# A change to a kernel

A Trainium2 kernel in Tile. Each change is traced through the code before it is run; then its result is given, and at the end why.

## The inputs

From the reference program:

~~~python
kernel_name = 'mk_hybrid_d2_jaxref_r8_9a4760'
~~~

The reference program's inputs, by name, type and shape:

~~~text
L0_attn_a_x: float32 [2, 512, 512]
L0_attn_a_Wq_d: float32 [512, 12]
L0_attn_a_bq_d: float32 [12]
L0_attn_a_W_qk: float32 [12, 128]
L0_attn_a_b_qk: float32 [128]
L0_attn_a_Wkv_d: float32 [512, 4]
L0_attn_a_bkv_d: float32 [4]
L0_attn_a_Wv_u: float32 [4, 512]
L0_attn_a_bv_u: float32 [512]
L0_attn_a_Wo: float32 [512, 512]
L0_attn_a_bo: float32 [512]
L0_attn_b_Wq: float32 [4096, 512]
L0_attn_b_Wkr: float32 [512, 512]
L0_attn_b_Wdk: float32 [512, 512]
L0_attn_b_Wupk: float32 [512, 512]
L0_attn_b_Wupv: float32 [1024, 512]
L0_attn_b_Wo: float32 [512, 4096]
L0_ffn_weight: float32 [512, 512]
L0_ffn_bias: float32 [512]
L0_ffn_lora_A: float32 [3, 16, 512]
L0_ffn_lora_B: float32 [3, 512, 16]
L0_ffn_lora_start_indices: int32 [4]
L1_attn_a_wq_a: float32 [192, 512]
L1_attn_a_q_norm_w: float32 [192]
L1_attn_a_wq_b: float32 [6144, 192]
L1_attn_a_wkv_a: float32 [128, 512]
L1_attn_a_kv_norm_w: float32 [64]
L1_attn_a_wkv_b: float32 [8192, 64]
L1_attn_a_wo: float32 [512, 4096]
L1_attn_b_qkv_w: float32 [512, 1536]
L1_attn_b_qkv_b: float32 [1536]
L1_attn_b_out_w: float32 [512, 512]
L1_attn_b_out_b: float32 [512]
L1_ffn_W_base: float32 [512, 512]
L1_ffn_b_base: float32 [512]
L1_ffn_W_router: float32 [8, 512]
L1_ffn_A: float32 [8, 16, 512]
L1_ffn_B: float32 [8, 512, 16]
~~~

## The kernel

This version passes the check below. Parts that the changes do not touch are left out, as marked.

~~~python
from contextlib import ExitStack
import numpy as np
import concourse.bass as bass
import concourse.tile as tile
from concourse import mybir
from concourse._compat import with_exitstack
from concourse.masks import make_identity
F32 = mybir.dt.float32
I32 = mybir.dt.int32
AF = mybir.ActivationFunctionType
ALU = mybir.AluOpType
AX = mybir.AxisListType
B, S, D = 2, 512, 512
P = 128
NT = S // P
KC = D // P
NTILES = B * NT
H = 32
class Block:
    def __init__(self, ctx, tc, x, out):
# ... lines 21 to 23 left out
        pool = lambda name, bufs, **kw: ctx.enter_context(tc.tile_pool(name=name, bufs=bufs, **kw))
        self.const = pool("const", 1)
        self.w = pool("w", 2)
        self.work = pool("work", 2)
        self.small = pool("small", 6)
        self.psum = pool("psum", 2, space=bass.MemoryType.PSUM)
        self.turns = 0
        self.x = []
        for t in range(NTILES):
            xt = self.const.tile([P, D], F32, tag=f"x{t}", name=f"x{t}")
            nc.sync.dma_start(out=xt, in_=x[t])
            self.x.append(xt)
        self.xT = [
            self.const.tile([P, KC, S], F32, tag=f"xT{b}", name=f"xT{b}") for b in range(B)
        ]
        self.ident = self.const.tile([P, P], F32, tag="ident", name="ident")
# ... lines 40 to 54 stand in the diff
        return t
    def load_row(self, src, width, tag, parts=P, dtype=F32):
        t = self.w.tile([parts, width], dtype, tag=tag, name=tag, bufs=1)
        self.nc.sync.dma_start(out=t, in_=src.broadcast_to([parts, width]))
        return t
    def bank(self, tag, bufs):
        return self.psum.tile([P, 512], F32, tag=tag, name=tag, bufs=bufs)
    def proj(self):
        return self.bank("pj", 2)
    def tr(self):
        return self.bank("tp", 2)
    def sc(self):
        return self.bank("sc", 3)
    def av(self):
        return self.bank("av", 1)
    def turn(self):
        self.turns = (self.turns + 1) % 8
        tag, bufs = (
            ("sc", 3), ("pj", 2), ("tp", 2), ("sc", 3), ("pj", 2), ("tp", 2), ("sc", 3), ("av", 1)
        )[self.turns]
        return self.bank(tag, bufs)
    def sm(self, width, tag):
        return self.small.tile([P, width], F32, tag=tag, name=tag)
    def chain(self, out, pairs):
        for i, (lhsT, rhs) in enumerate(pairs):
            self.nc.tensor.matmul(out, lhsT, rhs, start=(i == 0), stop=(i == len(pairs) - 1))
    def layernorm(self, t):
        nc = self.nc
        stats = self.sm(6, "ln_stats")
        nc.vector.bn_stats(stats, self.x[t])
        mv = self.sm(2, "ln_mv")
        nc.vector.bn_aggr(mv, stats)
        rstd = self.inv_sqrt(mv[:, 1:2], 1.0, 1e-5)
        xn = self.work.tile([P, D], F32, tag="xn", name="xn")
        nc.vector.tensor_scalar(xn, self.x[t], mv[:, 0:1], rstd, ALU.subtract, ALU.mult)
        tp = self.tr()
        for c in range(KC):
            nc.tensor.transpose(tp[:, bass.ts(c, P)], xn[:, bass.ts(c, P)], self.ident)
        nc.scalar.copy(
            self.xT[t // NT][:, :, bass.ts(t % NT, P)], tp.rearrange("p (c q) -> p c q", c=KC)
        )
    def inv_sqrt(self, v, scale, eps):
        ve = self.sm(1, "ve")
        self.nc.vector.tensor_scalar(ve, v, scale, eps, ALU.mult, ALU.add)
        r = self.sm(1, "rstd")
        self.nc.gpsimd.tensor_tensor(r, ve, self.mhalf, ALU.pow)
        return r
    def layernorm_all(self):
        for t in range(NTILES):
            self.layernorm(t)
    def add_bias(self, bias):
        for t in range(NTILES):
# ... lines 107 to 123 stand in the diff
            row = probs[:, qt, :kv]
            nc.scalar.activation(row, ps[:, :kv], AF.Exp, bias=nmax, scale=1.0, accum_out=total)
            inv = self.sm(1, "inv")
# ... lines 127 to 137 stand in the diff
                    tp[:, bass.ts(qt, P)], probs[:, qt, bass.ts(kc, P)], self.ident
                )
# ... lines 140 to 152 stand in the diff
        due = []
        for u in range(-1, n + 1):
            pieces = [due.pop(0)] if due else []
            for j in range(NT):
                for m, (kind, g) in enumerate(
                    ((0, 0), (1, 1), (0, 2), (1, 3), (0, 1), (1, 0), (0, 3), (1, 2))
                    if j
                    else ((0, 0), (0, 1), (0, 2), (0, 3), (1, 0), (1, 1), (1, 2), (1, 3))
                ):
                    if kind == 0 and u + 1 < n:
                        score(u + 1, j, g)
                    if kind == 1 and 0 <= u < n:
                        transposed(u, j, g)
                if pieces and j < 3:
                    of, done = pieces[0]
                    if done < len(after):
                        after[done](of)
                        pieces[0] = (of, done + 1)
            for of, done in pieces:
                for f in after[done:]:
                    f(of)
            if 0 <= u < n:
                values(u)
                due.append((u, 0))
            if u + 1 < n:
                maxima(u + 1)
    @staticmethod
    def run_units(units):
        prev, hook = None, None
        for front, back, after in units:
            state = front()
            if hook:
                hook()
            hook = None
            if prev:
                prev[0](prev[1])
                hook = prev[2]
            prev = (back, state, after)
        if hook:
            hook()
        prev[0](prev[1])
        if prev[2]:
            prev[2]()
def attn_latent_small(k, a):
    nc, tc = k.nc, k.tc
    with ExitStack() as ctx:
        lp = ctx.enter_context(tc.tile_pool(name="a", bufs=2))
        one = lambda shape, tag: lp.tile(shape, F32, tag=tag, name=tag, bufs=1)
# ... lines 201 to 210 left out
        wo = k.load(a["a_wo"], [P, KC, D], "w8", 5)
        bo = k.load_row(a["a_bo"], D, "bias")
        spare = 4
        nm = []
# ... lines 215 to 218 left out
        keys, qs, vals = [], [], []
        def prepare(b):
# ... lines 221 to 233 left out
            for t in range(8):
                g = t % 4
                rows = slice(32 * g, 32 * g + 32)
# ... lines 237 to 267 left out
        ps = k.proj()
# ... lines 269 to 273 left out
        ps = k.proj()
# ... lines 275 to 279 left out
        qm, probs, sums, ctxs = {}, {}, {}, {}
        rows = [slice(32 * g, 32 * g + 32) for g in range(4)]
        def score(u, qt, g):
            b, half, i = quartets[u]
            ps = k.turn()
            nc.tensor.matmul(
                ps,
                qs[b][rows[g], 4 * half + i, bass.ts(qt, P)],
                keys[b][rows[g]],
                start=True,
                stop=True,
            )
            at = 32 * g + spare
            nc.vector.tensor_reduce(
                nm[u % 2][:, qt, at : at + 1], ps, AX.X, ALU.max, negate=True
            )
        def maxima(u):
            b, half, i = quartets[u]
            tp = k.turn()
            for qt in range(NT):
                nc.tensor.transpose(tp[:, bass.ts(qt, P)], nm[u % 2][:, qt], k.ident)
            t = lp.tile([P, S], F32, tag="qm", name="qm")
            nc.vector.tensor_tensor(t, tp, qs[b][:, 4 * half + i], ALU.add)
            qm[u] = t
        def transposed(u, kc, g):
            b, half, i = quartets[u]
            if (u, kc) not in probs:
                tag, bufs = (("probs", 2), ("pT", 2), ("w8", 5))[(4 * u + kc) % 3]
                pool = k.w if tag == "w8" else k.work
                probs[u, kc] = pool.tile([P, 4, S], F32, tag=tag, name="pt", bufs=bufs)
            ps = k.turn()
            nc.tensor.matmul(
                ps, keys[b][rows[g], bass.ts(kc, P)], qm[u][rows[g]], start=True, stop=True
            )
            nc.scalar.activation(probs[u, kc][:, g], ps, AF.Exp)
        def values(u):
            b, half, i = quartets[u]
            acc = k.turn()
            for kc in range(NT):
                pt = probs.pop((u, kc))
                for g in range(4):
                    nc.tensor.matmul(
                        acc[rows[g]],
                        vals[b][:, kc, i],
                        pt[:, g],
                        start=(kc == 0),
                        stop=(kc == NT - 1),
                    )
            if i == 0:
                sums[b, half] = one([P, S], "raw")
                nc.scalar.copy(sums[b, half], acc)
            else:
                nc.vector.tensor_tensor(sums[b, half], acc, sums[b, half], ALU.add)
        def divide(u):
            b, half, i = quartets[u]
            if i < 3:
                return
            raw = sums[b, half]
            tp = k.turn()
            for qt in range(NT):
                nc.tensor.transpose(tp[:, bass.ts(qt, P)], raw[:, bass.ts(qt, P)], k.ident)
            part = tp.rearrange("p (n s) -> p n s", s=32)[:, :, 0:20].rearrange(
                "p n (i e) -> p n i e", e=5
            )
            inv = k.small.tile([P, 16, 4], F32, tag="inv_all", name="inv_all")
            nc.vector.reciprocal(inv, part[:, :, :, 4])
            if half == 0:
                ctxs[b] = one([P, 2, 16, 4, 4], "ctx")
            nc.vector.tensor_tensor(
                ctxs[b][:, half],
                part[:, :, :, 0:4],
                inv.unsqueeze(3).broadcast_to([P, 16, 4, 4]),
                ALU.mult,
            )
# ... lines 354 to 361 left out
        def project(u):
# ... lines 363 to 366 left out
            tp = k.turn()
            for t in range(NT):
                nc.tensor.transpose(tp[:, bass.ts(t, P)], flat[:, t], k.ident)
            ctxT = one([P, S], "ctxT")
# ... lines 371 to 375 left out
        with tc.manual_schedule(engines={mybir.EngineType.PE}):
# ... lines 377 to 379 left out
def ffn_lora(k, a):
    nc, tc = k.nc, k.tc
    with ExitStack() as ctx:
        lp = ctx.enter_context(tc.tile_pool(name="f0", bufs=2))
# ... lines 384 to 388 left out
        rows = k.load(a["c_lora"], [48, 3], "c_lora", 1)
# ... lines 390 to 392 left out
        for b in range(B):
# ... lines 394 to 396 left out
            both = lp.tile([48, 2], F32, tag="both", name="both")
# ... lines 398 to 415 left out
def attn_gqa(k, a):
    nc, tc = k.nc, k.tc
    G, J = 8, 4
    with ExitStack() as ctx:
        lp = ctx.enter_context(tc.tile_pool(name="b", bufs=2))
        one = lambda shape, tag: lp.tile(shape, F32, tag=tag, name=tag, bufs=1)
        wdk = k.load(a["b_wdk"], [P, KC, D], "w8", 5)
        tables = {}
# ... lines 424 to 426 left out
        def load(g):
            return dict(
                wq=k.load(a["b_wq"][g], [P, KC, J * P], "w8", 5),
                wo=k.load(a["b_wo"][g], [P, J, D], "w8", 5),
                wkr=k.load(a["b_wkr"][g], [P, KC, P], "w3", 6),
                wupk=k.load(a["b_wupk"][g], [P, KC, P], "w3", 6),
                wupv=k.load(a["b_wupv"][g], [P, KC, P], "w3", 6),
            )
# ... lines 435 to 444 left out
        def rope(ps, kind, out):
            cos, sin = tables["cos" + kind], tables["sin" + kind]
            t1 = lp.tile([P, S], F32, tag="t1", name="t1")
            t2 = lp.tile([P, S], F32, tag="t2", name="t2")
            nc.vector.tensor_tensor(t1, ps, cos, ALU.mult)
            nc.vector.tensor_tensor(t2[0:64], ps[64:128], sin[64:128], ALU.mult)
            nc.vector.tensor_tensor(t2[64:128], ps[0:64], sin[0:64], ALU.mult)
            nc.gpsimd.tensor_tensor(out, t1, t2, ALU.add)
        def prepare(w):
            kT, v = [], []
            for b in range(B):
                ps = k.proj()
                k.chain(
                    ps,
                    [(w["wkr"][:, c], k.xT[b][:, c]) for c in range(KC)]
                    + [(w["wupk"][:, c], ckvT[b][:, c]) for c in range(KC)],
                )
                kt = lp.tile([P, S], F32, tag=f"kT{b}", name=f"kT{b}")
                rope(ps, "k", kt)
                kT.append(kt)
                ps = k.proj()
                for t in range(NT):
                    k.chain(
                        ps[:, bass.ts(t, P)],
                        [(ckvT[b][:, c, bass.ts(t, P)], w["wupv"][:, c]) for c in range(KC)],
                    )
                vt = lp.tile([P, NT, P], F32, tag=f"v{b}", name=f"v{b}")
                nc.scalar.copy(vt.rearrange("p t d -> p (t d)"), ps)
                v.append(vt)
            return kT, v
        ctxs = {}
        def unit(w, kT, v, g, b, j):
            def front():
                ps = k.proj()
# ... lines 479 to 490 stand in the diff
                    ps = k.proj()
                    k.chain(ps, [(ctxs[b][:, i, bass.ts(t, P)], w["wo"][:, i]) for i in range(J)])
                    k.add_to_x(b * NT + t, ps)
            return front, back, after if j == J - 1 else None
        def units():
            nonlocal w
            for g in range(G):
                now = w
                if g + 1 < G:
                    w = load(g + 1)
                kT, v = prepare(now)
                for b in range(B):
                    for j in range(J):
                        yield unit(now, kT, v, g, b, j)
        k.run_units(units())
def attn_mla(k, a):
    nc, tc = k.nc, k.tc
    G, J = 8, 4
    QL, KL = 192, 64
    scale = float(1.0 / np.sqrt(np.float32(192)))
    with ExitStack() as ctx:
        lp = ctx.enter_context(tc.tile_pool(name="m", bufs=2))
        one = lambda shape, tag: lp.tile(shape, F32, tag=tag, name=tag, bufs=1)
        wa = k.load(a["m_wa"], [P, KC, QL + KL + 64], "w8", 5)
        nw = k.load_row(a["m_nw"], QL + KL, "m_nw")
        cosq, sinq = one([P, S], "cosq"), one([P, S], "sinq")
        nc.sync.dma_start(out=cosq[64:128], in_=a["c_m_cosq"])
        nc.sync.dma_start(out=sinq[64:128], in_=a["c_m_sinq"])
        cosk, sink = one([P, NT, 32], "cosk"), one([P, NT, 32], "sink")
        nc.sync.dma_start(out=cosk, in_=a["c_m_cosk"])
        nc.sync.dma_start(out=sink, in_=a["c_m_sink"])
        def load(g):
            w = dict(
                qn=k.load(a["m_wqn"][g], [P, J, QL], "w3", 6),
                wk=k.load(a["m_wk"][g], [P, J, KL], "w3", 6),
                wv=k.load(a["m_wv"][g], [P, J, KL], "w3", 6),
                wo=k.load(a["m_wo"][g], [P, J, D], "w8", 5),
                q0=lp.tile([P, J, P], F32, tag="q0", name="q0"),
                q1=lp.tile([64, J, P], F32, tag="q1", name="q1"),
            )
            nc.sync.dma_start(out=w["q0"][:, :, 64:128], in_=a["m_wpe0"][g])
            nc.sync.dma_start(out=w["q1"][:, :, 64:128], in_=a["m_wpe1"][g])
            return w
# ... lines 534 to 537 left out
        kT = [one([P, S], f"kT{b}") for b in range(B)]
        vals = [one([P, NT, KL], f"vals{b}") for b in range(B)]
        for t in range(NTILES):
            b, tt = divmod(t, NT)
# ... lines 542 to 556 left out
            t1 = lp.tile([P, 4, 32], F32, tag="kr", name="kr")
# ... lines 558 to 563 left out
            tp = k.tr()
# ... lines 565 to 570 left out
        def prepare(w):
# ... lines 572 to 576 left out
            nc.vector.tensor_copy(
                w["q0"][:, :, 0:KL], ps[:, : J * KL].rearrange("p (j c) -> p j c", j=J)
            )
            ps = k.proj()
            for j in range(J):
                nc.tensor.matmul(
                    ps[:64, bass.ts(j, KL)], w["qn"][:, j, P:QL], w["wk"][:, j], start=True, stop=True
# ... lines 584 to 588 left out
            for pair in range(J // 2):
                ps = k.proj()
                for e in range(2):
                    j = 2 * pair + e
                    nc.tensor.matmul(
                        ps[64 * e : 64 * e + 64], w["wv"][:, j], w["wo"][:, j], start=True, stop=True
                    )
                nc.scalar.copy(m[:, pair], ps)
            return m
        accs, ctxs = {}, {}
        def unit(w, m, b, j):
            pair, e = divmod(j, 2)
            def front():
                ps = k.proj()
                k.chain(ps, [(w["q0"][:, j], lat0[b]), (w["q1"][:, j], lat1[b])])
                q = lp.tile([P, S], F32, tag="q", name="q")
                t1 = lp.tile([P, S], F32, tag="t1", name="t1")
                t2 = lp.tile([P, S], F32, tag="t2", name="t2")
                nc.scalar.mul(q[0:64], ps[0:64], scale)
                pe = slice(64, 128)
                nc.vector.tensor_tensor(t1[pe], ps[pe], cosq[pe], ALU.mult)
# ... lines 610 to 624 stand in the diff
                for t in range(NT):
                    ps = k.proj()
                    k.chain(ps, [(ctxs[b][:, i, bass.ts(t, P)], m[:, i]) for i in range(J // 2)])
                    k.add_to_x(b * NT + t, ps)
            return front, back, after if j == J - 1 else None
        def units():
            nonlocal w
            for g in range(G):
                now = w
                if g + 1 < G:
                    w = load(g + 1)
                m = prepare(now)
                for b in range(B):
                    for j in range(J):
                        yield unit(now, m, b, j)
        k.run_units(units())
def ffn_moe(k, a, last=False):
    nc, tc = k.nc, k.tc
    E, R = 8, 16
    with ExitStack() as ctx:
        lp = ctx.enter_context(tc.tile_pool(name="f1", bufs=3))
        w = k.load(a["f1_w"], [P, KC, D], "w8", 5)
        war = k.load(a["f1_ar"], [P, KC, E * R + E], "w3", 6)
        wb = k.load(a["f1_b"], [P, D], "w3", 6)
# ... lines 649 to 652 left out
        def best(p, name):
            top = k.sm(1, name)
            nc.vector.tensor_reduce(top, p, AX.X, ALU.max)
            cand = lp.tile([P, E], F32, tag="cand", name="cand")
            nc.vector.scalar_tensor_tensor(cand, p, top, order, ALU.is_equal, ALU.mult)
            first = k.sm(1, "first")
# ... lines 659 to 662 left out
        def front(t):
# ... lines 664 to 675 left out
            both = k.sm(1, "both")
            nc.vector.tensor_tensor(both, p1, p2, ALU.add)
            inv = k.sm(1, "inv")
            nc.vector.reciprocal(inv, both)
            c1 = lp.tile([P, E], F32, tag="c1", name="c1")
            nc.vector.tensor_scalar(c1, hot1, p1, None, ALU.mult)
            c2 = lp.tile([P, E], F32, tag="c2", name="c2")
            nc.vector.scalar_tensor_tensor(c2, hot2, p2, c1, ALU.mult, ALU.add)
            comb = lp.tile([P, E], F32, tag="comb", name="comb")
            nc.vector.tensor_scalar(comb, c2, inv, 2.0, ALU.mult, ALU.mult)
            hw = lp.tile([P, E, R], F32, tag="hw", name="hw")
            nc.vector.tensor_tensor(
                hw,
                ps[:, : E * R].rearrange("p (e r) -> p e r", e=E),
                comb.unsqueeze(2).broadcast_to([P, E, R]),
                ALU.mult,
            )
            return hw
        def back(t, hw):
            b, cols = t // NT, bass.ts(t % NT, P)
            tp = k.tr()
            nc.tensor.transpose(tp[:, :P], hw.rearrange("p e r -> p (e r)"), k.ident)
            hT = lp.tile([P, P], F32, tag="hT", name="hT")
            nc.scalar.copy(hT, tp[:, :P])
            ps = k.sc()
            k.chain(ps, [(k.xT[b][:, c, cols], w[:, c]) for c in range(KC)] + [(hT, wb)])
            k.add_to_x(t, ps)
            if last:
                nc.sync.dma_start(out=k.out[t], in_=k.x[t])
        prev = None
        for t in range(NTILES):
            hw = front(t)
            if prev is not None:
# ... lines 709 to 718 stand in the diff
        wq = k.load(a["h_wq"], [P, KC, D], "w8", 5)
        wk = k.load(a["h_wk"], [P, KC, D], "w8", 5)
        wv = k.load(a["h_wv"], [P, KC, D], "w8", 5)
        wo = k.load(a["h_wo"], [P, T, D], "w8", 5)
        bq = k.load(a["h_bq"], [P, T], "h_bq", 1)
        bk = k.load(a["h_bk"], [P, T], "h_bk", 1)
# ... lines 725 to 811 stand in the diff
    attn_latent_small(k, a)
    ffn_lora(k, a)
# ... lines 814 to 821 stand in the diff
def _constants():
    p = np.arange(P)
    f = np.float32
    c = {}
    c["c_own"] = (
        np.arange(H)[None, None, :] == (np.arange(KC)[None, :, None] * 8 + p[:, None, None] // 16)
# ... lines 828 to 834 stand in the diff
            turn[m + 8, m] = -1.0
        else:
            turn[m - 8, m] = 1.0
    c["c_turn"] = turn
    pos = np.arange(S, dtype=f)
    inv = (1.0 / 10000.0 ** (np.arange(0, 128, 2, dtype=f) / f(128))).astype(f)
    ang = np.outer(pos, inv).astype(f)
    cos = np.concatenate([np.cos(ang), np.cos(ang)], -1).T
    sin = np.concatenate([np.sin(ang), -np.sin(ang)], -1).T
    scale = f(1.0) / np.sqrt(f(128))
    rot = (np.arange(64) < 32)[:, None]
    rot = np.concatenate([rot, rot])
    c["c_b_cosq"], c["c_b_sinq"] = cos * scale, sin * scale
    c["c_b_cosk"], c["c_b_sink"] = np.where(rot, cos, f(1)), np.where(rot, sin, f(0))
    inv = (1.0 / 10000.0 ** (np.arange(0, 64, 2, dtype=f) / f(64))).astype(f)
    ang = np.outer(pos, inv).astype(f)
    cos, sin = np.cos(ang), np.sin(ang)
    scale = f(1.0) / np.sqrt(f(192))
    c["c_m_cosq"] = np.concatenate([cos, cos], -1).T * scale
    c["c_m_sinq"] = np.concatenate([sin, -sin], -1).T * scale
    c["c_m_cosk"] = cos.reshape(NT, P, 32).transpose(1, 0, 2)
    c["c_m_sink"] = sin.reshape(NT, P, 32).transpose(1, 0, 2)
    inv = (1.0 / 10000.0 ** (np.arange(0, 8, dtype=f) / f(8))).astype(f)
    ang = np.outer(pos, inv).astype(f)
    cos, sin = np.tile(np.cos(ang), (1, 16)).T, np.tile(np.sin(ang), (1, 16)).T
    c["c_h_cos"], c["c_h_sin"] = cos, sin
    return {n: np.ascontiguousarray(v, dtype=f) for n, v in c.items()}
def _layout(i):
    o = {}
    o["x"] = i["L0_attn_a_x"].reshape(NTILES, P, D)
    wide = lambda w, n: np.pad(w, ((0, 0), (0, 32 - n)))
    wide = lambda w, n: np.pad(w, ((0, 0), (0, 32 - n)))
    wide = lambda w, n: np.pad(w, ((0, 0), (0, 32 - n)))
# ... lines 868 to 870 left out
    spare = np.zeros(28, np.float32)
    spare[0] = 1.0
# ... lines 873 to 888 left out
    heads = lambda w, n: w.reshape(n, w.shape[0] // n, w.shape[1])
    groups = lambda w: w.transpose(0, 2, 1).reshape(8, KC, P, -1).transpose(0, 2, 1, 3)
    o["b_wdk"] = _kmajor(i["L0_attn_b_Wdk"].T)
    o["b_wq"] = groups(heads(i["L0_attn_b_Wq"], 8))
    for name, at, src in (("b_wkr", 0, "L0_attn_b_Wkr"), ("b_wupk", 32, "L0_attn_b_Wupk")):
        w = heads(i[src], 8)
        pad = np.zeros((8, P, D), w.dtype)
        pad[:, at : at + 32] = w[:, :32]
        pad[:, at + 64 : at + 96] = w[:, 32:]
        o[name] = groups(pad)
    o["b_wupv"] = groups(heads(i["L0_attn_b_Wupv"], 8))
    o["b_wo"] = i["L0_attn_b_Wo"].T.reshape(8, 4, P, D).transpose(0, 2, 1, 3)
# ... lines 901 to 904 left out
    o["m_wa"] = _kmajor(
        np.concatenate([i["L1_attn_a_wq_a"], wkva[:64], deal(wkva[64:], 0)]).T
    )
    o["m_nw"] = np.concatenate([i["L1_attn_a_q_norm_w"], i["L1_attn_a_kv_norm_w"]]).reshape(1, 256)
    wqb = i["L1_attn_a_wq_b"].reshape(8, 4, 192, 192)
    o["m_wqn"] = wqb[:, :, :128].transpose(0, 2, 1, 3)
    wpe = deal(wqb[:, :, 128:], 2).transpose(0, 3, 1, 2)
    o["m_wpe0"], o["m_wpe1"] = wpe[:, :128], wpe[:, 128:]
    wkvb = i["L1_attn_a_wkv_b"].reshape(8, 4, 256, 64)
    o["m_wk"] = wkvb[:, :, :128].transpose(0, 2, 1, 3)
    o["m_wv"] = wkvb[:, :, 128:].transpose(0, 2, 1, 3)
    o["m_wo"] = i["L1_attn_a_wo"].T.reshape(8, 4, P, D).transpose(0, 2, 1, 3)
    o["f1_w"] = _kmajor(i["L1_ffn_W_base"].T)
    o["f1_ar"] = _kmajor(np.concatenate([i["L1_ffn_A"].reshape(P, D), i["L1_ffn_W_router"]]).T)
    o["f1_b"] = i["L1_ffn_B"].transpose(0, 2, 1).reshape(P, D)
    o["f1_bias"] = i["L1_ffn_b_base"].reshape(1, D)
    wqkv, bqkv = i["L1_attn_b_qkv_w"], i["L1_attn_b_qkv_b"]
    for n, name in enumerate("qkv"):
# ... lines 923 to 928 stand in the diff
    return o
def kernel(**inputs):
    import concourse.bacc as bacc
    from concourse.bass_utils import run_bass_kernel_spmd
    inputs = {n: np.asarray(v) for n, v in inputs.items()}
    arrays = {n: np.ascontiguousarray(v) for n, v in _layout(inputs).items()}
    arrays |= _constants()
    nc = bacc.Bacc("TRN2", target_bir_lowering=False, num_devices=1)
    aps = {
        n: nc.dram_tensor(f"in_{n}", v.shape, mybir.dt.from_np(v.dtype), kind="ExternalInput").ap()
        for n, v in arrays.items()
    }
# ... lines 941 to 944 left out
    return r.results[0]["out_0"].reshape(B, S, D)
~~~

## The check

Each version is built for the chip and then run in the instruction-level simulator with its race detector on. The run must end, and the outputs must be finite and agree with the reference within bounds. A version can fail by a data race, a semaphore race, a deadlock, NaN or inf, wrong values, a read of memory that it has not written, or a refusal by the build. The simulator fills memory that was never written with NaN and refuses most reads of bytes that still belong to an earlier tile. Tile gives a tile its slot at its first write; tiles of one tag take their slots in the order in which the code first writes them, while other ready work may be reordered; a deadlock over slots is found when the kernel is built.

## Change 1, to the kernel above

~~~diff
--- before.py
+++ after.py
@@ -40,15 +40,12 @@
         make_identity(nc, self.ident)
         self.mhalf = self.const.tile([P, 1], F32, tag="mhalf", name="mhalf")
         nc.gpsimd.memset(self.mhalf, -0.5)
-        self.masks = {}
-        for name, value, width in (("where", -1e30, P), ("add", -66504.0, S)):
-            m = self.const.tile([P, width], F32, tag=f"mask_{name}", name=f"mask_{name}")
-            nc.gpsimd.memset(m, 0.0)
-            nc.gpsimd.affine_select(
-                out=m, in_=m, compare_op=ALU.is_ge, fill=value, base=0,
-                pattern=[[-1, width]], channel_multiplier=1,
-            )
-            self.masks[name] = m
+        self.mask = self.const.tile([P, S], F32, tag="mask", name="mask")
+        nc.gpsimd.memset(self.mask, 0.0)
+        nc.gpsimd.affine_select(
+            out=self.mask, in_=self.mask, compare_op=ALU.is_ge, fill=-1e30, base=S - P,
+            pattern=[[-1, S]], channel_multiplier=1,
+        )
     def load(self, src, shape, tag, bufs=None, dtype=F32):
         t = self.w.tile(shape, dtype, tag=tag, name=tag, bufs=bufs)
         self.nc.sync.dma_start(out=t, in_=src)
@@ -107,17 +104,16 @@
             self.nc.gpsimd.tensor_tensor(self.x[t], self.x[t], bias, ALU.add)
     def add_to_x(self, t, ps):
         self.nc.vector.tensor_tensor(self.x[t], ps, self.x[t], ALU.add)
-    def softmax(self, qk, mask):
+    def softmax(self, qk):
         nc = self.nc
         probs = self.work.tile([P, NT, S], F32, tag="probs", name="probs")
         for qt in range(NT):
-            kv = (qt + 1) * P if mask == "where" else S
+            kv = (qt + 1) * P
             ps = self.sc()
             lhsT, rhs = qk(qt, kv)
             nc.tensor.matmul(ps[:, :kv], lhsT, rhs, start=True, stop=True)
-            if mask:
-                part = ps[:, qt * P : kv]
-                nc.vector.tensor_tensor(part, part, self.masks[mask][:, : kv - qt * P], ALU.add)
+            part = ps[:, qt * P : kv]
+            nc.vector.tensor_tensor(part, part, self.mask[:, S - P :], ALU.add)
             nmax = self.sm(1, "nmax")
             nc.vector.tensor_reduce(nmax, ps[:, :kv], AX.X, ALU.max, negate=True)
             total = self.sm(1, "total")
@@ -127,11 +123,11 @@
             nc.vector.reciprocal(inv, total)
             nc.gpsimd.tensor_scalar(row, row, inv, 1.0, ALU.mult, ALU.mult)
         return probs
-    def attend(self, probs, values, out, causal, first=True, last=True):
+    def attend(self, probs, values, out):
         nc = self.nc
         pT = self.work.tile([P, NT, S], F32, tag="pT", name="pT")
         for kc in range(NT):
-            q0 = kc if causal else 0
+            q0 = kc
             tp = self.tr()
             for qt in range(q0, NT):
                 nc.tensor.transpose(
@@ -140,13 +136,9 @@
             copy = nc.scalar.copy if kc % 2 else nc.vector.tensor_copy
             copy(pT[:, kc, q0 * P :], tp[:, q0 * P :])
         for kc in range(NT):
-            q0 = kc * P if causal else 0
+            q0 = kc * P
             nc.tensor.matmul(
-                out[:, q0:],
-                values(kc),
-                pT[:, kc, q0:],
-                start=(first and kc == 0),
-                stop=(last and kc == NT - 1),
+                out[:, q0:], values(kc), pT[:, kc, q0:], start=(kc == 0), stop=(kc == NT - 1)
             )
     @staticmethod
     def run_quartets(n, score, maxima, transposed, values, after):
@@ -479,12 +471,12 @@
                 k.chain(ps, [(w["wq"][:, c, bass.ts(j, P)], k.xT[b][:, c]) for c in range(KC)])
                 q = lp.tile([P, S], F32, tag="q", name="q")
                 rope(ps, "q", q)
-                return k.softmax(lambda qt, kv: (q[:, bass.ts(qt, P)], kT[b][:, :kv]), "where")
+                return k.softmax(lambda qt, kv: (q[:, bass.ts(qt, P)], kT[b][:, :kv]))
             def back(probs):
                 if j == 0:
                     ctxs[b] = lp.tile([P, J, S], F32, tag="ctxT", name="ctxT")
                 av = k.av()
-                k.attend(probs, lambda kc: v[b][:, kc], av, True)
+                k.attend(probs, lambda kc: v[b][:, kc], av)
                 nc.scalar.copy(ctxs[b][:, j], av)
             def after():
                 for t in range(NT):
@@ -610,15 +602,13 @@
                 nc.vector.tensor_tensor(t2[64:96], ps[96:128], sinq[96:128], ALU.mult)
                 nc.vector.tensor_tensor(t2[96:128], ps[64:96], sinq[64:96], ALU.mult)
                 nc.gpsimd.tensor_tensor(q[pe], t1[pe], t2[pe], ALU.add)
-                return k.softmax(lambda qt, kv: (q[:, bass.ts(qt, P)], kT[b][:, :kv]), "where")
+                return k.softmax(lambda qt, kv: (q[:, bass.ts(qt, P)], kT[b][:, :kv]))
             def back(probs):
                 if j == 0:
                     ctxs[b] = lp.tile([P, J // 2, S], F32, tag="ctxT", name="ctxT")
                 if e == 0:
                     accs[b] = k.av()
-                k.attend(
-                    probs, lambda kc: vals[b][:, kc], accs[b][64 * e : 64 * e + 64], True
-                )
+                k.attend(probs, lambda kc: vals[b][:, kc], accs[b][64 * e : 64 * e + 64])
                 if e == 1:
                     nc.scalar.copy(ctxs[b][:, pair], accs[b])
             def after():
@@ -709,10 +699,45 @@
                 back(*prev)
             prev = (t, hw)
         back(*prev)
-def attn_mha(k, a):
+def causal_exact(k, a):
+    nc, tc = k.nc, k.tc
+    limit = 16.0 * (33000.0 / 513.0) ** 2
+    with ExitStack() as ctx:
+        lp = ctx.enter_context(tc.tile_pool(name="g", bufs=1))
+        tile_of = lambda shape, tag, dtype=F32: lp.tile(shape, dtype, tag=tag, name=tag)
+        ones = tile_of([P, 1], "g_ones")
+        nc.gpsimd.memset(ones, 1.0)
+        norms = []
+        for n in "qk":
+            w = k.load(a["h_w" + n], [P, KC, D], "w8", 5)
+            row = tile_of([1, D], "g_b" + n)
+            nc.sync.dma_start(out=row, in_=a["h_r" + n])
+            sq = k.work.tile([P, KC, D], F32, tag="pT", name="sq")
+            nc.gpsimd.tensor_tensor(sq, w, w, ALU.mult)
+            ps = k.proj()
+            k.chain(ps[:1], [(ones, sq[:, c]) for c in range(KC)])
+            nc.vector.tensor_tensor(row, row, row, ALU.mult)
+            nc.vector.tensor_tensor(row, ps[:1], row, ALU.add)
+            norm = tile_of([1, H], "g_n" + n)
+            nc.vector.tensor_reduce(
+                norm, row.rearrange("p (h d) -> p h d", h=H), AX.X, ALU.add
+            )
+            norms.append(norm)
+        both = tile_of([1, H], "g_both")
+        nc.vector.tensor_tensor(both, norms[0], norms[1], ALU.mult)
+        below = tile_of([1, H], "g_below")
+        nc.vector.tensor_scalar(below, both, limit, None, ALU.is_lt)
+        every = tile_of([1, 1], "g_every")
+        nc.vector.tensor_reduce(every, below, AX.X, ALU.min)
+        flag = k.const.tile([1, 1], I32, tag="g_flag", name="g_flag")
+        nc.vector.tensor_copy(flag, every)
+        return nc.values_load(flag[0:1, 0:1], min_val=0, max_val=1)
+def attn_mha(k, a, exact):
     nc, tc = k.nc, k.tc
     T = 4
     scale = 0.25
+    spare = 16
+    masked = -66504.0 / scale
     with ExitStack() as ctx:
         lp = ctx.enter_context(tc.tile_pool(name="h", bufs=2))
         one = lambda shape, tag: lp.tile(shape, F32, tag=tag, name=tag, bufs=1)
@@ -725,87 +750,176 @@
         bv = k.load_row(a["h_bv"], D, "h_bv")
         bo = k.load_row(a["h_bo"], D, "bias")
         turn = k.load(a["c_turn"], [P, P], "w3", 6)
-        parity = k.load(a["c_parity"], [P, 2], "c_parity", 1)
-        tables = {}
-        for n in ("cos", "sin"):
-            tables[n] = one([P, S], n)
-            nc.sync.dma_start(out=tables[n], in_=a["c_h_" + n])
+        column = k.load(a["c_spare"], [P, 1], "c_spare", 1)
+        tables = {n: k.load(a["c_h_" + n], [P, S], "w3", 6) for n in ("cos", "sin")}
+        q = one([P, 8, S], "qs")
+        nc.gpsimd.memset(q, 0.0)
+        kk = one([P, 8, S], "ks")
+        nc.gpsimd.tensor_copy(
+            kk.rearrange("p t s -> p (t s)"), column.broadcast_to([P, 8 * S])
+        )
+        v = one([P, NT * H * 17 + 32], "vs")
+        nc.gpsimd.memset(v, 1.0)
+        v_of = lambda kc, head: v[:, (kc * H + head) * 17 : (kc * H + head) * 17 + 32]
+        nm = []
+        for i in range(2):
+            m = one([P, NT, P], f"nm{i}")
+            nc.gpsimd.memset(m, 0.0)
+            nm.append(m)
+        rows = [slice(32 * g, 32 * g + 32) for g in range(4)]
         k.layernorm_all()
         k.add_bias(bo)
         def rotated(b, w, bias, tt, out):
             ps = k.proj()
             k.chain(ps, [(w[:, c, bass.ts(tt, P)], k.xT[b][:, c]) for c in range(KC)])
-            y = lp.tile([P, S], F32, tag="y", name="y")
+            y = k.work.tile([P, S], F32, tag="xn", name="y")
             nc.scalar.activation(y, ps, AF.Identity, bias=bias[:, tt : tt + 1], scale=1.0)
             ps = k.proj()
             nc.tensor.matmul(ps, turn, y, start=True, stop=True)
-            t2 = lp.tile([P, S], F32, tag="t2", name="t2")
+            t2 = lp.tile([P, S], F32, tag="qm", name="t2")
             nc.vector.tensor_tensor(t2, ps, tables["sin"], ALU.mult)
-            nc.gpsimd.tensor_tensor(out, y, tables["cos"], ALU.mult)
-            nc.gpsimd.tensor_tensor(out, out, t2, ALU.add)
-        def values(b):
-            v = lp.tile([P, NT, H, 32], F32, tag="v", name="v")
-            nc.gpsimd.memset(v, 0.0)
+            nc.gpsimd.tensor_tensor(y, y, tables["cos"], ALU.mult)
+            nc.gpsimd.tensor_tensor(y, y, t2, ALU.add)
+            for n in range(8):
+                nc.sync.dma_start(
+                    out=out[32 * (n % 4) : 32 * (n % 4) + 16, 2 * tt + n // 4],
+                    in_=y[16 * n : 16 * n + 16],
+                )
+        def prepare(b):
+            for tt in range(T):
+                rotated(b, wq, bq, tt, q)
+                rotated(b, wk, bk, tt, kk)
             for t in range(NT):
-                ps = k.proj()
+                ps = k.sc()
                 k.chain(ps, [(k.xT[b][:, c, bass.ts(t, P)], wv[:, c]) for c in range(KC)])
-                for e in range(2):
-                    pick = lambda z: z.rearrange("p (n e d) -> p n e d", e=2, d=16)[:, :, e]
-                    nc.vector.tensor_tensor(
-                        v[:, t].rearrange("p (n e) s -> p n e s", e=2)[:, :, e, 16 * e : 16 * e + 16],
-                        pick(ps),
-                        pick(bv),
-                        ALU.add,
+                nc.vector.tensor_tensor(
+                    v[:, t * H * 17 : (t + 1) * H * 17].rearrange("p (h d) -> p h d", d=17)[:, :, 0:16],
+                    ps.rearrange("p (h d) -> p h d", d=16),
+                    bv.rearrange("p (h d) -> p h d", d=16),
+                    ALU.add,
+                )
+        def core(b, causal):
+            qm, probs, raws = {}, {}, {}
+            ctxt = lp.tile([P, NT, D], F32, tag="ctx", name="ctx", bufs=1)
+            if not causal:
+                wide = S + (NT - 1) * P
+                add = lp.tile([P, wide], F32, tag="add", name="add", bufs=1)
+                addT = lp.tile([P, wide], F32, tag="addT", name="addT", bufs=1)
+                for m, sign in ((add, 1), (addT, -1)):
+                    nc.gpsimd.memset(m, 0.0)
+                    nc.gpsimd.affine_select(
+                        out=m, in_=m, compare_op=ALU.is_ge, fill=masked,
+                        base=sign * (S - P), pattern=[[-sign, wide]],
+                        channel_multiplier=sign,
                     )
-            return v
-        def heads(b, tt):
-            q = lp.tile([P, S], F32, tag="q", name="q")
-            rotated(b, wq, bq, tt, q)
-            kr = lp.tile([P, S], F32, tag="kr", name="kr")
-            rotated(b, wk, bk, tt, kr)
-            kk = lp.tile([P, 2, S], F32, tag="kk", name="kk")
-            for e in range(2):
-                nc.gpsimd.tensor_scalar(
-                    kk[:, e], kr, parity[:, e : e + 1], scale, ALU.mult, ALU.mult
-                )
-            return q, kk
-        accs, ctxs = {}, {}
-        def unit(b, tt, n, q, kk, v):
-            g, e = divmod(n, 2)
-            rows = slice(32 * g, 32 * g + 32)
-            def front():
-                return k.softmax(
-                    lambda qt, kv: (q[rows, bass.ts(qt, P)], kk[rows, e, :kv]), "add"
-                )
-            def back(probs):
-                if tt == 0 and n == 0:
-                    ctxs[b] = one([P, T, S], "ctxT")
-                if n == 0:
-                    accs[b] = k.av()
-                k.attend(
-                    probs,
-                    lambda kc: v[:, kc, 8 * tt + n],
-                    accs[b][rows],
-                    False,
-                    first=(e == 0),
-                    last=(e == 1),
-                )
-                if n == 7:
-                    nc.scalar.copy(ctxs[b][:, tt], accs[b])
-            def after():
+            def score(u, qt, g):
+                kv = (qt + 1) * P if causal else S
+                ps = k.turn()
+                nc.tensor.matmul(
+                    ps[:, :kv],
+                    q[rows[g], u, bass.ts(qt, P)],
+                    kk[rows[g], u, :kv],
+                    start=True,
+                    stop=True,
+                )
+                at = 32 * g + spare
+                lo = S - (qt + 1) * P
+                mask = k.mask if causal else add
+                nc.vector.tensor_tensor_reduce(
+                    out=ps[:, :kv],
+                    in0=ps[:, :kv],
+                    in1=mask[:, lo : lo + kv],
+                    op0=ALU.add,
+                    op1=ALU.max,
+                    scale=1.0,
+                    scalar=-3e38,
+                    accum_out=nm[u % 2][:, qt, at : at + 1],
+                )
+            def maxima(u):
+                tp = k.turn()
+                for qt in range(NT):
+                    nc.tensor.transpose(tp[:, bass.ts(qt, P)], nm[u % 2][:, qt], k.ident)
+                t = lp.tile([P, S], F32, tag="qm", name="qm")
+                nc.vector.tensor_tensor(t, tp, q[:, u], ALU.add)
+                qm[u] = t
+            def transposed(u, kc, g):
+                if (u, kc) not in probs:
+                    tag, bufs = (
+                        ("probs", 2), ("pT", 2), ("probs", 2), ("pT", 2), ("w8", 5)
+                    )[(4 * u + kc) % 5]
+                    pool = k.w if tag == "w8" else k.work
+                    probs[u, kc] = [pool.tile([P, 4, S], F32, tag=tag, name="pt", bufs=bufs), 0]
+                pt = probs[u, kc][0]
+                lo = kc * P if causal else 0
+                ps = k.turn()
+                nc.tensor.matmul(
+                    ps[:, lo:],
+                    kk[rows[g], u, bass.ts(kc, P)],
+                    qm[u][rows[g], lo:],
+                    start=True,
+                    stop=True,
+                )
+                if not causal:
+                    at = S - P - kc * P
+                    nc.vector.tensor_tensor(ps, ps, addT[:, at : at + S], ALU.add)
+                nc.scalar.activation(pt[:, g, lo:], ps[:, lo:], AF.Exp, scale=scale)
+                probs[u, kc][1] += 1
+                if causal and probs[u, kc][1] == 4:
+                    diag = pt[:, :, lo : lo + P]
+                    nc.gpsimd.affine_select(
+                        out=diag, in_=diag, compare_op=ALU.is_ge, fill=0.0, base=0,
+                        pattern=[[0, 4], [1, P]], channel_multiplier=-1,
+                    )
+            def values(u):
+                acc = k.turn()
+                for kc in range(NT):
+                    pt = probs.pop((u, kc))[0]
+                    lo = kc * P if causal else 0
+                    for g in range(4):
+                        nc.tensor.matmul(
+                            acc[rows[g], lo:],
+                            v_of(kc, 4 * u + g),
+                            pt[:, g, lo:],
+                            start=(kc == 0),
+                            stop=(kc == NT - 1),
+                        )
+                raws[u] = lp.tile([P, S], F32, tag="raw", name="raw")
+                nc.scalar.copy(raws[u], acc)
+            def divide(u):
+                raw = raws.pop(u)
+                tp = k.turn()
+                for qt in range(NT):
+                    nc.tensor.transpose(tp[:, bass.ts(qt, P)], raw[:, bass.ts(qt, P)], k.ident)
+                part = tp.rearrange("p (t g e) -> p t g e", g=4, e=32)
+                inv = k.sm(16, "inv_all").rearrange("p (t g) -> p t g", g=4)
+                nc.vector.reciprocal(inv, part[:, :, :, spare])
+                nc.vector.tensor_tensor(
+                    ctxt[:, :, 64 * u : 64 * u + 64].rearrange("p t (g d) -> p t g d", g=4),
+                    part[:, :, :, 0:16],
+                    inv.unsqueeze(3).broadcast_to([P, NT, 4, 16]),
+                    ALU.mult,
+                )
+            with tc.manual_schedule(engines={mybir.EngineType.PE}):
+                k.run_quartets(8, score, maxima, transposed, values, [divide])
+            ctxT = k.work.tile([P, T, S], F32, tag="probs", name="ctxT", bufs=2)
+            for c in range(T):
+                tp = k.turn()
                 for t in range(NT):
-                    ps = k.proj()
-                    k.chain(ps, [(ctxs[b][:, i, bass.ts(t, P)], wo[:, i]) for i in range(T)])
-                    k.add_to_x(b * NT + t, ps)
-            return front, back, after if (tt, n) == (T - 1, 7) else None
-        def units():
-            for b in range(B):
-                v = values(b)
-                for tt in range(T):
-                    q, kk = heads(b, tt)
-                    for n in range(8):
-                        yield unit(b, tt, n, q, kk, v)
-        k.run_units(units())
+                    nc.tensor.transpose(
+                        tp[:, bass.ts(t, P)], ctxt[:, t, bass.ts(c, P)], k.ident
+                    )
+                copy = nc.scalar.copy if c % 2 else nc.vector.tensor_copy
+                copy(ctxT[:, c], tp)
+            for t in range(NT):
+                ps = k.turn()
+                k.chain(ps, [(ctxT[:, i, bass.ts(t, P)], wo[:, i]) for i in range(T)])
+                k.add_to_x(b * NT + t, ps)
+        for b in range(B):
+            prepare(b)
+            with tc.If(exact != 0) as branch:
+                core(b, True)
+            with branch.Else():
+                core(b, False)
 @with_exitstack
 def kernel_body(ctx: ExitStack, tc: tile.TileContext, a: dict, out: bass.AP):
     k = Block(ctx, tc, a["x"], out)
@@ -814,8 +928,9 @@
     attn_gqa(k, a)
     ffn_lora(k, a)
     attn_mla(k, a)
+    exact = causal_exact(k, a)
     ffn_moe(k, a)
-    attn_mha(k, a)
+    attn_mha(k, a, exact)
     ffn_moe(k, a, last=True)
 def _kmajor(w):
     return w.reshape(-1, P, w.shape[-1]).transpose(1, 0, 2)
@@ -828,7 +943,7 @@
     ).astype(f)
     c["c_lora"] = (np.arange(48)[:, None] // 16 == np.arange(3)).astype(f)
     c["c_order"] = (8.0 - np.arange(8, dtype=f))[None, :]
-    c["c_parity"] = ((p[:, None] // 16) % 2 == np.arange(2)).astype(f)
+    c["c_spare"] = -(p[:, None] % 32 == 16).astype(f)
     turn = np.zeros((P, P), f)
     for m in range(P):
         if m % 16 < 8:
@@ -923,6 +1038,8 @@
         o["h_w" + name] = _kmajor(wqkv[:, n * D : (n + 1) * D])
     o["h_bq"] = bqkv[:D].reshape(KC, P).T
     o["h_bk"] = bqkv[D : 2 * D].reshape(KC, P).T
+    o["h_rq"] = bqkv[:D].reshape(1, D)
+    o["h_rk"] = bqkv[D : 2 * D].reshape(1, D)
     o["h_bv"] = bqkv[2 * D :].reshape(1, D)
     o["h_wo"] = _kmajor(i["L1_attn_b_out_w"])
     o["h_bo"] = i["L1_attn_b_out_b"].reshape(1, D)
~~~

### Trace

1. Hunks in order.
- `Block`: two masks become one `self.mask` [P, S], `base=S - P`, fill -1e30.
- `softmax`, `attend` and their callers in `attn_gqa`, `attn_mla`: causal only, `mask[:, S - P :]`.
- `causal_exact`: new; tags `w8`, `pT`, `pj`, pool `g`, `g_flag`, `values_load`.
- `attn_mha`: new tiles `qs`, `ks`, `vs`, `nm0/1`, `ctx`, `add`, `addT`, `raw`, `qm`; SBUF to SBUF DMAs; `tensor_tensor_reduce` on PSUM; quartets under `tc.If`/`Else`.
- `kernel_body`, `c_spare`, `h_rq`, `h_rk`.

2. Mask. The select keeps 0 where 384 + p - i >= 0. In `softmax`, column 384 + c is kept for c <= p, the old "where" mask. In `score`, `lo = S - (qt + 1) * P`: qt=0 reads 384:512; qt=3 reads 0:512. Key c is kept for c <= qt*128 + p. For `add` (width 896): qt=0 reads 384:896, qt=3 reads 0:512, same condition. For `addT`: kept where i - p - 384 >= 0; with `at = 384 - 128*kc` that is query >= kc*128 + p. All slices are in bounds.

3. `attend` with `q0 = kc` and start/stop on kc equals the old causal call with default flags. Nothing changes in gqa or mla.

4. `causal_exact`. `sq` [P,4,512] is the size of tag `pT`. The matmul of `ones` [128,1] with `sq[:, c]` writes `ps[:1]`, 512 columns, one bank. The add takes one PSUM input. Sums over 16 columns give 32 per-head norms. `limit` = 16*(64.33)^2 ≈ 66200. The weight scale comes from `setup_inputs`, which is not printed, so the branch taken is not fixed by the code; both are traced.

5. Layout of `q` and `kk`. `rotated` sends `y[16n:16n+16]` to rows 32*(n%4), slot 2tt + n//4. For tt=0, n=5: head 5 lands in g=1, u=1, and 4u+g = 5. For tt=3, n=7: head 31, g=3, u=7. This agrees with `v_of(kc, 4 * u + g)`. Rows 16..31 of each group come from `memset(q, 0.0)` and from the copy of `column`, so every contracted row is written. Partition offsets of 16 occur only in DMAs.

6. Sign of the maximum. Does a positive max get subtracted? `accum_out` writes +max at column 32g+16 of `nm`; the rest is the memset zero. The transpose puts it in row 32g+16 of `qm`. `c_spare` is `-(p % 32 == 16).astype(f)`; the method call binds first, so the value is -1.0. The transposed matmul yields k·q - max. In `score`, row 16 of `q` is 0, so the -1 adds nothing. The sign closes.

7. Scale. The old code scaled keys by 0.25 and added -66504. The new scores are unscaled, `masked = -66504/0.25`, and `Exp` has `scale=scale`; the results are equal.

8. Overflow on the diagonal block in the causal branch. `Exp` covers `pt[:, g, lo:]` before the `affine_select` zeroes entries above the diagonal. Such an entry is exp(0.25*(s - max over allowed keys)); inf needs a raw gap above about 355. With layernormed inputs and 16-wide heads that needs very large weights. The select keeps c - p >= 0, query >= key, and fills 0.0. The risk depends on data and is small.

9. Sums in `values`. `v` is 4*32*17+32 = 2208 wide, memset to 1.0; data fill columns 0:16 of each 17. `v_of` last slice: 127*17 = 2159 to 2191, in bounds. Output row 16 is the softmax denominator; rows 17..31 are finite values of the next head and unused. Each g has `start` at kc=0 in its own quadrant over all 512 columns. The Trainium skill, PSUM — Partial Sum Buffer, states that groups in different quadrants of one bank are independent. Later kc add on `lo:` only and read only `pt[:, g, lo:]`, which `Exp` wrote. All `values` matmuls contract 128 rows, so no two row tiles share a bank; each `score` and `transposed` takes its own `k.turn()` tile.

10. `divide`: `part[p, t, g, e]`, reciprocal of e=16, written to columns 64u+16g+d, the head order `wo` expects. u=0..7 fills 0:512. In `run_quartets`, unit 7 is queued at u=7 and popped at u=8; its `score` and `transposed` are skipped, `divide(7)` runs at j=0.

11. Slots for `pt`. All four tiles of a unit live until `values(u)`. Index (4u+kc)%5: u=0 gives probs, pT, probs, pT; u=1 gives w8, probs, pT, probs; u=2 pT, w8, probs, pT; u=4 probs... (16%5=1) pT, probs, pT, w8. No unit needs more than 2 probs, 2 pT, 1 w8. Is a `w8` slot free? Tag has 5; `wq`, `wk`, `wv`, `wo` hold 4 across the branches. The fifth was held by `f1_w` of the previous `ffn_moe`, whose readers precede. The last `ffn_moe` loads into `w8` after. Successive `w8` tiles are five indices apart, in different units, and `values(u)` precedes `transposed(u+1)` on PE. `w3` holds `turn`, cos, sin: 3 of 6. No cycle appears. `ctxT` takes `probs` after all `values`.

12. `qm` and `nm`. `qm[u]` is read during trip u, `maxima(u+1)` writes the second slot at its end. `nm[(u+1)%2]` is written in trip u, after `maxima(u-1)` read it. `t2` on tag `qm` lives outside the branch and is released in `rotated`. `raw` has 2 slots, one pending.

13. Space per partition. const: x 16, xT 16, ident 0.5, mask 2 = 34.5 KiB. w: `w8` 40, `w3` 6 × 3072 B (m_wqn [P,4,192]) = 18, bias 2, h_bv 2, m_nw 1, about 63 plus left-out loads. work: xn 4, probs 16, pT 16 = 36. small about 3.75. Base about 137. Pool `h`: qs 16, ks 16, vs 8.6, nm 4, qm 4, ctx 8, add and addT 7, raw 4 = 67.6 KiB. Total about 205 KiB against about 208 usable. In bytes, `h`: 16384*2 + 8832 + 4096 + 4096 + 8192 + 7168 + 4096 = 69248; const 35328 plus small tiles; w 64512; work 36864; sum 205952 against about 212,800, leaving about 6,850 B for `small`, small tiles and tags whose lines are left out. It fits on the printed lines, narrowly. Moving the tables to `w3` and `y` to `xn` keeps them out of this sum.

14. Legality. GpSimd operands are all SBUF. `tensor_tensor_reduce` has one PSUM input, fp32 PSUM output in place, and a column as accumulator. The Trainium skill does not say how that call, `values_load`, or slot-sharing under `tc.If` are checked. A VectorE read-write of a bank is ordered by Tile against the PE writer of the same tile.

15. Weighing. No printed line gives a certain fault. Ranked risks: a build refusal from space or the conditional blocks; a slot deadlock from outer-pool tags inside the branches; inf on the diagonal block. The riskiest access is the `w8` `pt` tile inside the branch, closed by `% 5` leaving one such tile per unit beside four held weights. The version is expected to pass.

Verdict before the run: it passes the check (chance of passing: 57 in 100).

### Result

The version deadlocked.

~~~text
DeadlockException: Deadlock detected!
Tile pt_16233 (needed by I-16032, BassTileConditionalBlock from kernel.py::919) is waiting for a slot of tag 'w8' of pool 'w' (bufs=5); only 4 of that tag's slots are held (by w8_15670, w8_15672, w8_15674, w8_15676), but this control-flow block can't start until as many are free as its body uses.
If the tiles on a line above must be live at the same time, raise bufs= for their tag or give some of them another tag.
  line 1059, in kernel: with tile.TileContext(nc) as tc:
~~~

## Trying a fix

The message says the conditional block that holds `pt_16233` cannot start: of tag `w8` (`bufs=5`) four slots are held, and the block needs as many free as its body uses. The four are likely `wq`, `wk`, `wv` and `wo`, which later work still reads, so one slot is left. In `transposed`, `(4 * u + kc) % 5` equals 4 at indices 4, 9, 14, 19, 24 and 29, so a branch makes six `w8` tiles. Step 11 counted one per unit, but the block needs its slots free before it starts, so it evidently needs more than one. The line with `("w8", 5)` set this off. A repair must make the body claim no `w8` slot. One tile written before the branch and reused inside does that without the 8192 bytes of a new tag.

~~~diff
--- before.py
+++ after.py
@@ -746,4 +746,6 @@
         wv = k.load(a["h_wv"], [P, KC, D], "w8", 5)
         wo = k.load(a["h_wo"], [P, T, D], "w8", 5)
+        extra = k.w.tile([P, 4, S], F32, tag="w8", name="extra", bufs=5)
+        nc.gpsimd.memset(extra, 0.0)
         bq = k.load(a["h_bq"], [P, T], "h_bq", 1)
         bk = k.load(a["h_bk"], [P, T], "h_bk", 1)
@@ -848,6 +850,9 @@
                         ("probs", 2), ("pT", 2), ("probs", 2), ("pT", 2), ("w8", 5)
                     )[(4 * u + kc) % 5]
-                    pool = k.w if tag == "w8" else k.work
-                    probs[u, kc] = [pool.tile([P, 4, S], F32, tag=tag, name="pt", bufs=bufs), 0]
+                    if tag == "w8":
+                        fresh = extra
+                    else:
+                        fresh = k.work.tile([P, 4, S], F32, tag=tag, name="pt", bufs=bufs)
+                    probs[u, kc] = [fresh, 0]
                 pt = probs[u, kc][0]
                 lo = kc * P if causal else 0
~~~

The `memset` gives `extra` the fifth `w8` slot before either block, so the bodies claim none. Reuse is ordered: `values(u)` reads `extra` before the next unit's `Exp` overwrites it, and no unit takes it twice. It adds no bytes. The last `ffn_moe` waits for a slot until the second block ends, without a cycle. A fault behind the first may show: the blocks also need `probs`, `pT` and `qm` slots, and the `tensor_tensor_reduce` is untested. Chance of passing: 71 in 100.

The patched version passed the check.

The run confirms that the block starts once the body claims no `w8` slot, though it was not run on a chip. The patch cures the fault for the check and gives up the rotation of `w8` slots in the body. "A repair must make the body claim no `w8` slot" is too strong: a claim of one would fit. "Until the second block ends" is false: `wq`, `wk` and `wv` are last read in `prepare(1)`.

## Why change 1 failed

The deciding rules come from the message and from the text of the check: a control-flow block cannot start until the slots that its body has yet to take are free, while a tile in straight-line code needs one slot at its first write. The four holders, `wq`, `wk`, `wv` and `wo`, are all read again after the first block, in `prepare(1)` and in the second block, so waiting cannot help. `attn_latent_small` borrows `w8` likewise and passes; no printed `tc.If` encloses it, and some of its lines are left out.

On a chip. The build stops while the instructions are being ordered, so no program exists and nothing reaches a chip.

The trace in hindsight. Step 11 went wrong at "No cycle appears." Its indices recount correctly, but it treated the inside of a conditional block as if the code were straight-line, so that one free slot could serve all six tiles in turn. Its "hold 4 across the branches" holds for the first block alone: of the four, only `wo` is read after `prepare(1)`.

Step 14 left open how slot-sharing under `tc.If` is checked, and step 15 ranked a slot deadlock second, yet took the `w8` tile to be "closed by `% 5` leaving one such tile per unit beside four held weights". That bounds the live tiles, not the demand at block entry.

The printed code showed the asymmetry: `probs` and `pT` have no holder that must outlive the block's start, while `w8` has four.

The space sum, 205952 B, recounts, and the patched version adds no bytes to it. The lines behind the diagonal-`Exp` risk are unchanged there, so neither is a fault in this check; that pass settles nothing about the chip, and the result does not print which branch ran.

To carry over. When code moves under `tc.If` or into another control-flow block and allocates tiles of an outer pool's tag, count that tag's slots held across the block's entry and set the free ones against the slots that the body may use, not against the one tile live at a time. That demand is not the plain count of tiles: the patched body takes thirteen `pT` tiles per branch and passes with two slots.
